# Per-image softmax-mixed 3x3 convolution of group-normalised input, with residual

A Trainium2 kernel in raw Bass, and a series of changes to it. Each change is traced through the code, then its result is given.

The kernel handles 32 images as 16 pairs, two images of 64 channels on 128 partitions. SyncE loads pairs into the four-slot ring `x_sb` and stores results. VectorE computes statistics, softmax logits, the mixed weights and most of the low fp16 parts, while ScalarE makes most of the high fp16 parts and empties all but the last region of `acc` into `o_sb`. GpSimd builds the constants and makes half of the low inputs for the first four pairs. TensorE sums three products per group (high by high, low weights by high inputs, high weights by low inputs) in three slots of two `acc` banks. All ordering between engines comes from semaphores whose cumulative counts are compared by `wait_ge`.

## The inputs

The reference program's inputs, by name, type and shape:

~~~text
x: float32 [32, 64, 56, 56]
L0_conv_weight: float32 [4, 64, 64, 3, 3]
L0_conv_bias: float32 [4, 64]
L0_conv_fc1_w: float32 [4, 64]
L0_conv_fc1_b: float32 [4]
L0_conv_fc2_w: float32 [4, 4]
L0_conv_fc2_b: float32 [4]
~~~

## The kernel

This version passes the check below.

~~~python
import concourse.bass as bass
from concourse import mybir
from concourse.alu_op_type import AluOpType as ALU
from contextlib import ExitStack
B, C, H, W, K, TAPS = 32, 64, 56, 56, 4, 9
PAIRS = B // 2
P = 2 * C
PIX = H * W
CENTRE = 4
REGION = H // 2
ROWS = 7
GROUPS = REGION // ROWS
GN = ROWS * W
HALF = REGION * W
SLOTS = 3
SPLIT = HALF + 2 * GN + W
LAST_ROWS = (8, 8, 7, 5)
TAP_ORDERS = ((4, 3, 5, 0, 1, 2, 6, 7, 8), (4, 3, 5, 6, 7, 8, 0, 1, 2))
CHUNK = 448
CHUNKS = PIX // CHUNK
PIECES = ((0, 2), (2, 4), (4, 6), (6, 7))
PIECE_OF = (0, 0, 1, 1, 2, 2, 3)
GATE = 1
XSCALE = 512.0
WLIMIT = 32768.0
EPS = 1e-5
ROOT_BITS = float(0x5F3759DF)
DOWN = 2.0 ** -40
FC1, BIAS, B1, FC2 = 0, K, 2 * K, 3 * K
SMALL = FC2 + K * (K + 1)
ONE, RANGE, WEIGHTS = K, K + 1, K + 2
SUMS = K + 2
TURNED = (2, 3, 0, 1)
X_RING = 4
WARM_PRODUCTS = (38, 8, 10, 5, 5, 4, 3)
EARLY = 4
GROUPED = 8
SUMS_AT = ((1, 2, 6), (1, 2, 2), (1, 2, 2), (1, 1, 8), (1, 0, 8), (1, 0, 1), (0, 2, 6), (0, 2, 4), (1, 0, 2))
SUMS_LATER = (1, 0, TAPS)
LED = 7
PART_ORDER = ((0, 0), (0, 1), (1, 0), (1, 1), (0, 2), (1, 2), (2, 0), (2, 1), (2, 2))
PARTS = tuple(slice(3 * row * C, 3 * (row + 1) * C) for row in (1, 0, 2))
def band(p, g, r):
    rows = LAST_ROWS if p == PAIRS - 1 else GROUPS * (ROWS,)
    at = sum(rows[:g])
    if r == 0:
        row = rows[-1] + at if g < GROUPS - 1 else 0
    else:
        row = REGION + at
    return row, rows[g], at * W
def mixed(p):
    return len(PARTS) * min(p + 1, EARLY) + (1 + p + 1 - EARLY if p >= EARLY else 0)
def mixtures(p):
    return len(PARTS) * min(p + 1, EARLY) + max(0, p + 1 - EARLY)
def shares(p, n=0):
    return n * K - max(0, n - 2) if p == 0 else K * (mixtures(p - 1) + n) - 1
def lows(p):
    return p + len(PARTS)
def dynamic_conv(nc, x, w_t, small, out):
    fp32, fp16 = mybir.dt.float32, mybir.dt.float16
    ACT, AX = mybir.ActivationFunctionType, mybir.AxisListType
    x_d = x.rearrange("(p i) c h w -> p (i c) (h w)", i=2)
    out_d = out.rearrange("(p i) c h w -> p (i c) (h w)", i=2)
    ctx = ExitStack()
    with ctx:
        def sb(name, shape, dt=fp32):
            return ctx.enter_context(nc.sbuf_tensor(name, shape, dt))
        def ps(name):
            return ctx.enter_context(nc.psum_tensor(name, [P, 512], fp32))
        def sem(name):
            return ctx.enter_context(nc.semaphore(name))
        x_sb = [sb(f"x{i}", [P, PIX]) for i in range(X_RING)]
        xh = [sb(f"xh{i}", [P, PIX], fp16) for i in range(2)]
        xl = [sb(f"xl{i}", [P, PIX], fp16) for i in range(2)]
        o_sb = [[sb(f"o{i}{r}", [P, HALF]) for r in range(2)] for i in range(2)]
        w_sb = sb("w_sb", [P, K, TAPS * C])
        mix = sb("mix", [P, TAPS * C])
        wh = [sb(f"wh{i}", [P, TAPS * C], fp16) for i in range(2)]
        wl = [sb(f"wl{i}", [P, TAPS * C], fp16) for i in range(2)]
        small_sb = sb("small_sb", [P, SMALL])
        ones = sb("ones", [P, P])
        scale = sb("scale", [P, P])
        eye = sb("eye", [P, C])
        half_power = sb("half_power", [P, 1])
        b1_part = sb("b1_part", [P, K])
        warm = sb("warm", [P, 1])
        wsquares = sb("wsquares", [P, 1])
        wnorms = sb("wnorms", [P, 1])
        wbound = sb("wbound", [P, 1])
        stats = sb("stats", [P, 2, CHUNKS * 6])
        own = sb("own", [P, 2])
        mv = sb("mv", [P, 2])
        guess = sb("guess", [P, 1])
        vhalf = sb("vhalf", [P, 1])
        square = sb("square", [P, 1])
        part_guess = sb("part_guess", [P, 1])
        series = sb("series", [P, 1])
        diff = sb("diff", [P, 1])
        newton = sb("newton", [P, 1])
        better = sb("better", [P, 1])
        rstd = sb("rstd", [P, 1])
        fdiff = sb("fdiff", [P, K])
        sums = sb("sums", [P, SUMS])
        prod = sb("prod", [P, K, K + 1])
        logit = sb("logit", [P, K])
        nmax = sb("nmax", [P, 1])
        ex = sb("ex", [P, K])
        exsum = sb("exsum", [P, 1])
        stdx = sb("stdx", [P, 1])
        rsum = sb("rsum", [P, 1])
        wrange = sb("wrange", [P, 1])
        bprod = sb("bprod", [P, K])
        bsum = sb("bsum", [P, 1])
        gm = [sb(f"gm{i}", [P, 1]) for i in range(2)]
        std = [sb(f"std{i}", [P, 1]) for i in range(2)]
        xsc = [sb(f"xsc{i}", [P, 1]) for i in range(2)]
        xof = [sb(f"xof{i}", [P, 1]) for i in range(2)]
        wsc = [sb(f"wsc{i}", [P, 1]) for i in range(2)]
        par = [sb(f"par{i}", [P, 2]) for i in range(2)]
        crossed = [sb(f"crossed{i}", [P, 2]) for i in range(2)]
        acc = [[ps(f"acc{t}{r}") for r in range(2)] for t in range(SLOTS)]
        tiny = [ps(f"tiny{m}") for m in range(2)]
        s_small = sem("s_small")
        s_weights = [sem(f"s_weights{n}") for n in range(2)]
        s_range = sem("s_range")
        s_std = sem("s_std")
        s_rstd = sem("s_rstd")
        s_const = sem("s_const")
        s_warm = sem("s_warm")
        s_wsquares = sem("s_wsquares")
        s_wnorms = sem("s_wnorms")
        x_piece = [sem(f"x_piece{n}") for n in range(len(PIECES))]
        x_in = [[sem(f"x_in{i}{n}") for n in range(2)] for i in range(X_RING)]
        dch = sem("dch")
        gch = sem("gch")
        s_chunk = sem("s_chunk")
        s_eps = sem("s_eps")
        s_stats = sem("s_stats")
        s_other = sem("s_other")
        s_sums = sem("s_sums")
        s_norm = sem("s_norm")
        s_fc1 = sem("s_fc1")
        s_bound = sem("s_bound")
        s_logit = sem("s_logit")
        s_wsc = sem("s_wsc")
        s_exp = sem("s_exp")
        s_part = sem("s_part")
        s_share = sem("s_share")
        s_bias = sem("s_bias")
        s_mix = sem("s_mix")
        s_wh = sem("s_wh")
        s_wl = sem("s_wl")
        s_xn = [sem(f"s_xn{half}") for half in range(2)]
        s_xh = [sem(f"s_xh{half}") for half in range(2)]
        s_quarter = [sem(f"s_quarter{n}") for n in range(4)]
        s_strip = sem("s_strip")
        s_scaled = sem("s_scaled")
        s_xl = [sem(f"s_xl{half}") for half in range(2)]
        s_xl_first = sem("s_xl_first")
        s_par = sem("s_par")
        s_outp = [sem(f"s_outp{i}") for i in range(2)]
        s_conv = sem("s_conv")
        s_res = sem("s_res")
        s_res_last = sem("s_res_last")
        stored = [[sem(f"stored{i}{r}") for r in range(2)] for i in range(2)]
        def rows_of(t, half):
            return t[:, half * HALF:(half + 1) * HALF]
        halves = (slice(0, C), slice(C, P))
        last_pair = PAIRS - 1
        def high_inputs_made(engine, p, half):
            if p < EARLY:
                for n in (2 * half, 2 * half + 1):
                    engine.wait_ge(s_quarter[n], p + 1)
            else:
                engine.wait_ge(s_xh[half], p - EARLY + 1)
        def upper_rows(p, g):
            row, rows, at = band(p, g, 0)
            return out_d[p][:, row * W:(row + rows) * W], o_sb[p % 2][0][:, at:at + rows * W]
        def lower_rows(p, m, g):
            row, rows, at = band(p, g, 1)
            return out_d[p][halves[m], row * W:(row + rows) * W], o_sb[p % 2][1][halves[1 - m], at:at + rows * W]
        block = ctx.enter_context(nc.Block())
        @block.sync
        def _(sp):
            def load_quarter(p, n):
                if p >= X_RING:
                    for half in range(2):
                        sp.wait_ge(s_xl[half], p - X_RING + 1)
                pixels = slice(n * HALF // 2, (n + 1) * HALF // 2)
                sp.dma_start(x_sb[p % X_RING][:, pixels], x_d[p, :, pixels]).then_inc(x_in[p % X_RING][n % 2], 16)
            def quarter_landed(p, n):
                sp.wait_ge(x_in[p % X_RING][n % 2], 32 * (p // X_RING - (p % X_RING == 0)) + 16 * (n // 2 + 1))
            def cross_params(p):
                i = p % 2
                sp.wait_ge(s_par, p + 1)
                for m in range(2):
                    sp.dma_start(crossed[i][halves[1 - m], :], par[i][halves[m], :]).then_inc(s_outp[i], 16)
            def store_group(p, g):
                i, n = p % 2, GROUPS * p + g
                sp.wait_ge(s_res, 2 * n + 1)
                sp.dma_start(*upper_rows(p, g)).then_inc(stored[i][0], 16)
                sp.wait_ge(s_res, 2 * n + 2)
                for m in range(2):
                    sp.dma_start(*lower_rows(p, m, g)).then_inc(stored[i][1], 16)
            for n, (first, end) in enumerate(PIECES):
                pixels = slice(first * CHUNK, end * CHUNK)
                sp.dma_start(x_sb[0][:, pixels], x_d[0, :, pixels]).then_inc(x_piece[n], 16)
            sp.wait_ge(x_piece[GATE], 16)
            for n, ks in enumerate((slice(0, 2), slice(2, K))):
                sp.dma_start(w_sb[:, ks, :], w_t[:, ks, :]).then_inc(s_weights[n], 16)
            sp.wait_ge(s_weights[0], 16)
            for n in range(4):
                load_quarter(1, n)
            cross_params(0)
            for p in range(2, X_RING):
                for n in range(4):
                    if n >= 2:
                        quarter_landed(p, n - 2)
                    else:
                        quarter_landed(p - 1, n + 2)
                    load_quarter(p, n)
            for p in range(PAIRS):
                for g in range(GROUPS if p < last_pair else GROUPS - 1):
                    store_group(p, g)
                    if g == 2 and p < last_pair:
                        cross_params(p + 1)
                    if p + X_RING < PAIRS and (p >= GROUPED or g == 2):
                        load_quarter(p + X_RING, 0 if p < GROUPED else g)
                if p < GROUPED:
                    for n in range(1, 4):
                        if n >= 2:
                            quarter_landed(p + X_RING, n - 2)
                        load_quarter(p + X_RING, n)
            i, g = last_pair % 2, GROUPS - 1
            sp.wait_ge(s_res, 2 * GROUPS * PAIRS - 1)
            sp.dma_start(*upper_rows(last_pair, g)).then_inc(stored[i][0], 16)
            sp.wait_ge(s_res_last, 1)
            sp.dma_start(*lower_rows(last_pair, 0, g)).then_inc(stored[i][1], 16)
            for i in range(2):
                for r in range(2):
                    sp.wait_ge(stored[i][r], 16 * (1 + r) * GROUPS * PAIRS // 2)
        @block.gpsimd
        def _(pool):
            nc.gpsimd.memset(ones[:], 1.0)
            nc.gpsimd.memset(half_power[:], 0.5)
            nc.gpsimd.memset(scale[:], 1.0 / DOWN / WLIMIT)
            nc.gpsimd.memset(sums[:], 1.0 / C)
            nc.gpsimd.memset(eye[:], 0.0).then_inc(s_const, 1)
            pool.wait_ge(s_const, 1)
            nc.gpsimd.affine_select(out=eye[:], in_=eye[:], compare_op=ALU.not_equal, fill=1.0, base=0,
                                    pattern=[[-1, C]], channel_multiplier=1).then_inc(s_const, 1)
            pool.wait_ge(s_const, 2)
            nc.gpsimd.affine_select(out=eye[:], in_=eye[:], compare_op=ALU.not_equal, fill=1.0, base=-C,
                                    pattern=[[-1, C]], channel_multiplier=1).then_inc(s_const, 1)
            pool.wait_ge(s_small, 16)
            nc.gpsimd.tensor_scalar(b1_part[:], small_sb[:, B1:B1 + K], 1.0 / C, None,
                                    ALU.mult).then_inc(s_const, 1)
            pool.wait_ge(s_const, 4)
            def second_low_inputs(p):
                pool.wait_ge(s_xn[1], p + 1)
                high_inputs_made(pool, p, 1)
                pool.wait_ge(s_xl[0], p + 1)
                if p >= 2:
                    pool.wait_ge(s_conv, 2 * GROUPS * (p - 1))
                i = p % 2
                for start, end, done in ((HALF, SPLIT, s_xl_first), (SPLIT, PIX, s_xl[1])):
                    nc.gpsimd.tensor_tensor(xl[i][:, start:end], x_sb[p][:, start:end], xh[i][:, start:end],
                                            ALU.subtract).then_inc(done, 1)
            pool.wait_ge(s_wsquares, 1)
            nc.gpsimd.tensor_tensor(wnorms[:], wsquares[:], half_power[:], ALU.pow).then_inc(s_wnorms, 1)
            for p in range(EARLY):
                second_low_inputs(p)
        @block.vector
        def _(dve):
            LINKS = 5
            def link(n, ins):
                ins.then_inc(dch, 1)
                dve.wait_ge(dch, n)
            swap = [n ^ 1 for n in range(32)]
            def chunk_stats(p, start=0, end=CHUNKS):
                for t in range(start, end):
                    if p == 0:
                        dve.wait_ge(x_piece[PIECE_OF[t]], 16)
                    elif t == start:
                        for n in range(2):
                            dve.wait_ge(x_in[p % X_RING][n], 32 * (p // X_RING + (p % X_RING != 0)))
                    if p >= 1 and t == 0:
                        dve.wait_ge(s_norm, p)
                    ins = nc.vector.bn_stats(stats[:, 0, 6 * t:6 * t + 6], x_sb[p % X_RING][:, t * CHUNK:(t + 1) * CHUNK])
                    if t == 0:
                        ins.then_inc(s_chunk, 1)
                    elif t == 2:
                        dve.wait_ge(s_chunk, p + 1)
                        nc.vector.tensor_scalar(stats[:, 0, 2:3], stats[:, 0, 2:3], EPS * PIX, None,
                                                ALU.add).then_inc(s_eps, 1)
                if end == CHUNKS:
                    ins.then_inc(s_stats, 1)
            def swap_last_stats(p):
                dve.wait_ge(s_stats, p + 1)
                dve.wait_ge(s_eps, p + 1)
                nc.vector.stream_shuffle(stats[:, 1, :], stats[:, 0, :], swap).then_inc(s_other, 1)
            def group_stats(p):
                tt, ts, stt = nc.vector.tensor_tensor, nc.vector.tensor_scalar, nc.vector.scalar_tensor_tensor
                n, i = 8 * p, p % 2
                def glink(n, ins):
                    ins.then_inc(gch, 1)
                    dve.wait_ge(gch, n)
                nc.vector.bn_aggr(own[:], stats[:, 0, :]).then_inc(gch, 1)
                dve.wait_ge(s_other, p + 1)
                glink(n + 2, nc.vector.bn_aggr(mv[:], stats[:].rearrange("p a b -> p (a b)")))
                var = mv[:, 1:2]
                ts(guess[:].bitcast(mybir.dt.int32), var.bitcast(mybir.dt.int32), -0.5, ROOT_BITS, ALU.mult,
                   ALU.add).then_inc(gch, 1)
                ts(vhalf[:], var, -0.5, None, ALU.mult)
                tt(diff[:], own[:, 0:1], mv[:, 0:1], ALU.subtract).then_inc(gch, 1)
                dve.wait_ge(gch, n + 4)
                stt(out=square[:], in0=guess[:], scalar=guess[:], in1=var, op0=ALU.mult, op1=ALU.mult).then_inc(gch, 1)
                ts(part_guess[:], guess[:], 0.375, None, ALU.mult)
                dve.wait_ge(gch, n + 5)
                stt(out=series[:], in0=square[:], scalar=-10.0 / 3.0, in1=square[:], op0=ALU.add,
                    op1=ALU.mult).then_inc(gch, 1)
                if p >= 2:
                    for half in range(2):
                        dve.wait_ge(s_xn[half], p - 1)
                ts(gm[i][:], mv[:, 0:1], 1.0, None, ALU.mult)
                dve.wait_ge(gch, n + 6)
                stt(out=better[:], in0=series[:], scalar=5.0, in1=part_guess[:], op0=ALU.add,
                    op1=ALU.mult).then_inc(gch, 1)
                if p == 0:
                    dve.wait_ge(s_const, 4)
                    dve.wait_ge(s_small, 16)
                ts(fdiff[:], small_sb[:, FC1:FC1 + K], diff[:], None, ALU.mult)
                dve.wait_ge(gch, n + 7)
                glink(n + 8, stt(out=newton[:], in0=better[:], scalar=better[:], in1=vhalf[:], op0=ALU.mult, op1=ALU.mult))
                stt(out=rstd[:], in0=newton[:], scalar=1.5, in1=better[:], op0=ALU.add, op1=ALU.mult).then_inc(s_rstd, 1)
                dve.wait_ge(s_rstd, p + 1)
                if p >= 1:
                    dve.wait_ge(s_fc1, 2 * p)
                deviation = dict(in0=var, scalar=1.0 / WLIMIT, in1=rstd[:], op0=ALU.mult, op1=ALU.mult)
                if p >= 1:
                    stt(out=std[i][:], **deviation).then_inc(s_std, 1)
                stt(out=sums[:, 0:K], in0=fdiff[:], scalar=rstd[:], in1=b1_part[:], op0=ALU.mult, op1=ALU.add)
                if p == 0:
                    stt(out=sums[:, RANGE:RANGE + 1], **deviation).then_inc(s_sums, 1)
                else:
                    dve.wait_ge(s_std, p)
                    dve.wait_ge(s_bound, 1)
                    tt(sums[:, RANGE:RANGE + 1], std[i][:], wbound[:], ALU.add).then_inc(s_sums, 1)
                ts(xsc[i][:], rstd[:], XSCALE, None, ALU.mult)
                ts(xof[i][:], mv[:, 0:1], -XSCALE, rstd[:], ALU.mult, ALU.mult).then_inc(s_norm, 1)
                if p == 0:
                    stt(out=std[0][:], **deviation)
                if 1 <= p < PAIRS - 1:
                    chunk_stats(p + 1, 0, 1)
            def logits(p):
                n = LINKS * p
                dve.wait_ge(s_fc1, 2 * (p + 1))
                fc2 = small_sb[:, FC2:SMALL].rearrange("p (j k) -> p j k", k=K + 1)
                link(n + 1, nc.vector.scalar_tensor_tensor(
                    out=prod[:], in0=tiny[p % 2][:, 0:K + 1].unsqueeze(1).to_broadcast([P, K, K + 1]), scalar=0.0,
                    in1=fc2, op0=ALU.max, op1=ALU.mult))
                link(n + 2, nc.vector.tensor_reduce(logit[:], prod[:], AX.X, ALU.add))
                nc.vector.tensor_reduce(nmax[:], logit[:], AX.X, ALU.max, negate=True).then_inc(s_logit, 1)
            def scale_step(p, k):
                n, i = LINKS * p, p % 2
                if k == 0:
                    nc.vector.tensor_reduce(exsum[:], ex[:], AX.X, ALU.add).then_inc(dch, 1)
                elif k == 1:
                    dve.wait_ge(dch, n + 3)
                    nc.vector.scalar_tensor_tensor(out=stdx[:], in0=std[i][:], scalar=WLIMIT, in1=exsum[:],
                                                   op0=ALU.mult, op1=ALU.mult).then_inc(dch, 1)
                    total = tiny[i][:, RANGE:RANGE + 1]
                    if p == 0:
                        dve.wait_ge(s_range, 1)
                        nc.vector.scalar_tensor_tensor(
                            out=wrange[:], in0=tiny[1][:, WEIGHTS:WEIGHTS + 1], scalar=total, in1=exsum[:],
                            op0=ALU.add, op1=ALU.mult).then_inc(dch, 1)
                    else:
                        nc.vector.tensor_scalar(wrange[:], total, exsum[:], None, ALU.mult).then_inc(dch, 1)
                elif k == 2:
                    dve.wait_ge(dch, n + 5)
                    nc.vector.reciprocal(wsc[i][:], wrange[:]).then_inc(s_wsc, 1)
            def share(p, k, part, done):
                columns = dict(out=mix[:, part], in0=w_sb[:, k, part])
                if done > shares(p):
                    dve.wait_ge(s_part, done)
                if k == 0:
                    ins = nc.vector.tensor_scalar(**columns, scalar1=ex[:, 0:1], scalar2=None, op0=ALU.mult)
                else:
                    ins = nc.vector.scalar_tensor_tensor(**columns, scalar=ex[:, k:k + 1], in1=mix[:, part],
                                                         op0=ALU.mult, op1=ALU.add)
                ins.then_inc(s_part, 1)
            def add_residual():
                centre = mix[:, CENTRE * C:(CENTRE + 1) * C]
                nc.vector.scalar_tensor_tensor(out=centre, in0=eye[:], scalar=stdx[:], in1=centre,
                                               op0=ALU.mult, op1=ALU.add).then_inc(s_mix, 1)
            def mixture(p):
                dve.wait_ge(s_exp, p + 1)
                dve.wait_ge(s_wh, mixed(p - 1))
                done = shares(p)
                for k in range(K):
                    share(p, k, slice(0, TAPS * C), done + k)
                    scale_step(p, k)
                    params_step(p, k)
                dve.wait_ge(s_part, done + K)
                add_residual()
            def last_quarter(p):
                i = p % 2
                dve.wait_ge(s_norm, p + 1)
                if p >= 2:
                    dve.wait_ge(s_conv, 2 * GROUPS * (p - 1))
                pixels = slice(3 * HALF // 2, PIX)
                nc.vector.tensor_scalar(xh[i][:, pixels], x_sb[p][:, pixels], xsc[i][:], xof[i][:], ALU.mult,
                                        ALU.add).then_inc(s_quarter[3], 1)
            def first_mixture():
                dve.wait_ge(s_exp, 1)
                part = PARTS[0]
                dve.wait_ge(s_weights[0], 16)
                share(0, 0, part, 0)
                scale_step(0, 0)
                share(0, 1, part, 1)
                scale_step(0, 1)
                dve.wait_ge(s_weights[1], 16)
                share(0, 2, part, 2)
                scale_step(0, 2)
                dve.wait_ge(s_part, 3)
                add_residual()
                dve.wait_ge(s_mix, 1)
                share(0, 3, part, 3)
                for n, part in enumerate(PARTS[1:], 1):
                    if n == 2:
                        dve.wait_ge(s_share, 1)
                    for k in range(n - 1, K):
                        share(0, k, part, shares(0, n) + k - (n - 1))
                        if k == n:
                            low_part(n - 1)
                        if n == 1:
                            params_step(0, k)
                normalise_first_quarter()
                low_part(2)
            def mixture_in_parts(p):
                dve.wait_ge(s_exp, p + 1)
                dve.wait_ge(s_wh, mixed(p - 1))
                for n, part in enumerate(PARTS):
                    if n == 2:
                        last_quarter(p)
                    done = shares(p, n)
                    for k in range(K):
                        share(p, k, part, done + k)
                        if n == 0:
                            scale_step(p, k)
                        elif n == 1:
                            params_step(p, k)
                    if n == 0:
                        dve.wait_ge(s_part, done + K)
                        add_residual()
            def low_part(n):
                dve.wait_ge(s_wh, n + 1)
                part = PARTS[n]
                nc.vector.scalar_tensor_tensor(out=wl[0][:, part], in0=mix[:, part], scalar=wsc[0][:], in1=wh[0][:, part],
                                               op0=ALU.mult, op1=ALU.subtract).then_inc(s_wl, 1)
            def weights_bound():
                dve.wait_ge(s_range, 1)
                nc.vector.tensor_scalar(wbound[:], tiny[1][:, WEIGHTS:WEIGHTS + 1], 1.0 / C, None,
                                        ALU.mult).then_inc(s_bound, 1)
            def low_weights(p):
                i = p % 2
                dve.wait_ge(s_wh, mixed(p))
                if p >= 2:
                    dve.wait_ge(s_conv, 2 * GROUPS * (p - 1))
                nc.vector.scalar_tensor_tensor(out=wl[i][:], in0=mix[:], scalar=wsc[i][:], in1=wh[i][:],
                                               op0=ALU.mult, op1=ALU.subtract).then_inc(s_wl, 1)
            def low_inputs(p, half):
                i = p % 2
                dve.wait_ge(s_xn[half], p + 1)
                high_inputs_made(dve, p, half)
                if p >= 2:
                    dve.wait_ge(s_conv, 2 * GROUPS * (p - 1))
                nc.vector.tensor_tensor(rows_of(xl[i], half), rows_of(x_sb[p % X_RING], half),
                                        rows_of(xh[i], half), ALU.subtract).then_inc(s_xl[half], 1)
            def normalise(p, half):
                high_inputs_made(dve, p, half)
                i = p % 2
                v = rows_of(x_sb[p % X_RING], half)
                nc.vector.tensor_scalar(v, v, xsc[i][:], xof[i][:], ALU.mult, ALU.add).then_inc(s_xn[half], 1)
            def params_step(p, k):
                n, i = LINKS * p, p % 2
                if k == 0:
                    if p >= 2:
                        dve.wait_ge(s_res, 2 * GROUPS * (p - 1))
                    total = tiny[i][:, RANGE:RANGE + 1]
                    if p == 0:
                        nc.vector.tensor_scalar(par[0][:, 0:1], tiny[1][:, WEIGHTS:WEIGHTS + 1], total, 1.0 / XSCALE,
                                                ALU.add, ALU.mult)
                    else:
                        nc.vector.tensor_scalar(par[i][:, 0:1], total, 1.0 / XSCALE, None, ALU.mult)
                    nc.vector.tensor_tensor(bprod[:], ex[:], small_sb[:, BIAS:BIAS + K], ALU.mult).then_inc(s_bias, 1)
                elif k == 1:
                    nc.vector.reciprocal(rsum[:], exsum[:])
                    dve.wait_ge(s_bias, 2 * p + 1)
                    nc.vector.tensor_reduce(bsum[:], bprod[:], AX.X, ALU.add).then_inc(s_bias, 1)
                elif k == 2:
                    dve.wait_ge(s_bias, 2 * p + 2)
                    nc.vector.tensor_scalar(par[i][:, 1:2], bsum[:], rsum[:], gm[i][:], ALU.mult,
                                            ALU.add).then_inc(s_par, 1)
            def normalise_first_quarter():
                dve.wait_ge(s_quarter[0], 1)
                v = x_sb[0][:, 0:HALF // 2]
                nc.vector.tensor_scalar(v, v, xsc[0][:], xof[0][:], ALU.mult, ALU.add).then_inc(s_scaled, 1)
            nc.vector.memset(warm[:], 0.0).then_inc(s_warm, 1)
            chunk_stats(0)
            swap_last_stats(0)
            group_stats(0)
            logits(0)
            first_mixture()
            weights_bound()
            chunk_stats(1, 0, 1)
            dve.wait_ge(s_scaled, 1)
            low_inputs(0, 0)
            chunk_stats(1, 1, CHUNKS)
            swap_last_stats(1)
            group_stats(1)
            for p in range(1, EARLY):
                logits(p)
                mixture_in_parts(p)
                normalise(p, 0)
                low_weights(p)
                low_inputs(p, 0)
                chunk_stats(p + 1, 1, CHUNKS)
                swap_last_stats(p + 1)
                group_stats(p + 1)
            for p in range(EARLY, PAIRS):
                logits(p)
                if p + 1 < PAIRS:
                    chunk_stats(p + 1, 1, 2)
                mixture(p)
                if p + 1 < PAIRS:
                    chunk_stats(p + 1, 2, 5)
                low_weights(p)
                if p <= LED:
                    normalise(p, 0)
                if p + 1 < PAIRS:
                    chunk_stats(p + 1, 5, CHUNKS)
                low_inputs(p, 0)
                low_inputs(p, 1)
                if p + 1 < PAIRS:
                    swap_last_stats(p + 1)
                    group_stats(p + 1)
            i, n = last_pair % 2, GROUPS * PAIRS - 1
            dve.wait_ge(s_outp[i], 32 * (last_pair // 2 + 1))
            dve.wait_ge(s_conv, 2 * n + 2)
            _, rows, at = band(last_pair, GROUPS - 1, 1)
            nc.vector.tensor_scalar(o_sb[i][1][:, at:HALF], acc[n % SLOTS][1][:, 0:rows * W], crossed[i][:, 0:1],
                                    crossed[i][:, 1:2], ALU.mult, ALU.add).then_inc(s_res_last, 1)
        @block.scalar
        def _(act):
            def normalise(p, half):
                i = p % 2
                act.wait_ge(s_xh[half], p - EARLY + 1)
                v = rows_of(x_sb[p % X_RING], half)
                nc.scalar.activation(v, v, ACT.Identity, bias=xof[i][:], scale=xsc[i][:]).then_inc(s_xn[half], 1)
            def normalise_quarter(p, n):
                i = p % 2
                act.wait_ge(s_quarter[n], p + 1)
                v = x_sb[p][:, n * HALF // 2:(n + 1) * HALF // 2]
                ins = nc.scalar.activation(v, v, ACT.Identity, bias=xof[i][:], scale=xsc[i][:])
                if n % 2 == 1:
                    ins.then_inc(s_xn[n // 2], 1)
            def high_quarter(p, n):
                i = p % 2
                act.wait_ge(s_norm, p + 1)
                if p >= 2:
                    act.wait_ge(s_conv, 2 * GROUPS * (p - 1))
                pixels = slice(n * HALF // 2, (n + 1) * HALF // 2)
                nc.scalar.activation(xh[i][:, pixels], x_sb[p][:, pixels], ACT.Identity,
                                     bias=xof[i][:], scale=xsc[i][:]).then_inc(s_quarter[n], 1)
            def first_high(first, end, done):
                act.wait_ge(s_norm, 1)
                pixels = slice(first * GN, end * GN)
                nc.scalar.activation(xh[0][:, pixels], x_sb[0][:, pixels], ACT.Identity,
                                     bias=xof[0][:], scale=xsc[0][:]).then_inc(done, 1)
            def high_from_x(p, half):
                i = p % 2
                act.wait_ge(s_norm, p + 1)
                if p >= 2:
                    act.wait_ge(s_conv, 2 * GROUPS * (p - 1))
                nc.scalar.activation(rows_of(xh[i], half), rows_of(x_sb[p % X_RING], half), ACT.Identity,
                                     bias=xof[i][:], scale=xsc[i][:]).then_inc(s_xh[half], 1)
            def high_weights(p):
                i = p % 2
                act.wait_ge(s_mix, p + 1)
                act.wait_ge(s_wsc, p + 1)
                if p >= 2:
                    act.wait_ge(s_conv, 2 * GROUPS * (p - 1))
                high, mixed_w = (t.rearrange("p (r n) -> p r n", r=3) for t in (wh[i], mix))
                for rows in (slice(1, 2), slice(0, 3, 2)) if p == EARLY else (slice(0, 3),):
                    nc.scalar.activation(high[:, rows], mixed_w[:, rows], ACT.Copy, scale=wsc[i][:]).then_inc(s_wh, 1)
            def high_weights_part(p, n):
                i = p % 2
                if n == 0:
                    act.wait_ge(s_mix, p + 1)
                    if p == 0:
                        act.wait_ge(s_part, K)
                    act.wait_ge(s_wsc, p + 1)
                    if p >= 2:
                        act.wait_ge(s_conv, 2 * GROUPS * (p - 1))
                else:
                    act.wait_ge(s_part, shares(p, n + 1))
                part = PARTS[n]
                nc.scalar.activation(wh[i][:, part], mix[:, part], ACT.Copy, scale=wsc[i][:]).then_inc(s_wh, 1)
            def first_share(n):
                act.wait_ge(s_exp, 1)
                nc.scalar.activation(mix[:, PARTS[n]], w_sb[:, 0, PARTS[n]], ACT.Copy,
                                     scale=ex[:, 0:1]).then_inc(s_share, 1)
            def squares():
                act.wait_ge(s_weights[0], 16)
                nc.scalar.activation(o_sb[0][0][:, 0:2 * TAPS * C], w_sb[:, 0:2, :].rearrange("p k n -> p (k n)"),
                                     ACT.Square, scale=DOWN, accum_out=wsquares[:]).then_inc(s_wsquares, 1)
            def exponentials(p):
                act.wait_ge(s_logit, p + 1)
                nc.scalar.activation(ex[:], logit[:], ACT.Exp, bias=nmax[:]).then_inc(s_exp, 1)
            def results(p, g, regions=range(2)):
                i, n = p % 2, GROUPS * p + g
                for r in regions:
                    if g == 0:
                        if r == 0:
                            act.wait_ge(s_par, p + 1)
                        else:
                            act.wait_ge(s_outp[i], 32 * (p // 2 + 1))
                        if p == 0:
                            act.wait_ge(s_wsquares, 1)
                        if p >= 2:
                            act.wait_ge(stored[i][r], 16 * (1 + r) * GROUPS * (p // 2))
                    act.wait_ge(s_conv, 2 * n + r + 1)
                    scales = (par, crossed)[r][i]
                    _, rows, at = band(p, g, r)
                    nc.scalar.activation(o_sb[i][r][:, at:at + rows * W], acc[n % SLOTS][r][:, 0:rows * W], ACT.Identity,
                                         bias=scales[:, 1:2], scale=scales[:, 0:1]).then_inc(s_res, 1)
            act.dma_start(small_sb[:], small).then_inc(s_small, 16)
            act.wait_ge(s_warm, 1)
            nc.scalar.activation(warm[:], warm[:], ACT.Exp)
            squares()
            first_high(1, 2, s_strip)
            exponentials(0)
            first_high(4, 5, s_strip)
            first_high(2, 4, s_quarter[1])
            first_high(5, 6, s_quarter[2])
            high_weights_part(0, 0)
            first_high(6, 8, s_quarter[3])
            first_high(0, 1, s_quarter[0])
            first_share(2)
            high_weights_part(0, 1)
            normalise_quarter(0, 1)
            high_weights_part(0, 2)
            normalise_quarter(0, 2)
            normalise_quarter(0, 3)
            for p in range(1, EARLY):
                results(p - 1, 0)
                results(p - 1, 1, (0,))
                high_quarter(p, 0)
                exponentials(p)
                results(p - 1, 1, (1,))
                high_quarter(p, 2)
                results(p - 1, 2)
                high_weights_part(p, 0)
                high_quarter(p, 1)
                high_weights_part(p, 1)
                results(p - 1, 3)
                high_weights_part(p, 2)
                normalise_quarter(p, 2)
                normalise_quarter(p, 3)
            results(3, 0)
            results(3, 1, (0,))
            exponentials(4)
            results(3, 1, (1,))
            high_from_x(4, 0)
            high_from_x(4, 1)
            high_weights(4)
            results(3, 2)
            results(3, 3)
            normalise(4, 1)
            for p in range(4, PAIRS):
                if p > LED:
                    results(p - 1, 3)
                if p + 1 < PAIRS:
                    if p < LED:
                        high_from_x(p + 1, 0)
                        exponentials(p + 1)
                        results(p, 0)
                        high_from_x(p + 1, 1)
                        results(p, 1)
                        high_weights(p + 1)
                        results(p, 2)
                        results(p, 3)
                        normalise(p + 1, 1)
                    else:
                        high_from_x(p + 1, 0)
                        exponentials(p + 1)
                        results(p, 0)
                        high_from_x(p + 1, 1)
                        high_weights(p + 1)
                        normalise(p + 1, 0)
                        results(p, 1)
                        normalise(p + 1, 1)
                        results(p, 2)
                else:
                    for g in range(GROUPS - 1):
                        results(p, g)
                    results(p, GROUPS - 1, (0,))
                    act.wait_ge(s_res_last, 1)
                    act.dma_start(*lower_rows(p, 1, GROUPS - 1)).then_inc(stored[p % 2][1], 16)
        @block.tensor
        def _(pe):
            def image_sums(p):
                pe.wait_ge(s_sums, p + 1)
                if p >= 2:
                    pe.wait_ge(s_par, p - 1)
                for m in range(2):
                    nc.tensor.matmul(tiny[p % 2][halves[m], 0:SUMS], ones[halves[m], 0:C], sums[halves[m], :],
                                     start=True, stop=True).then_inc(s_fc1, 1)
            def first_range():
                pe.wait_ge(s_wnorms, 1)
                nc.tensor.matmul(tiny[1][:, WEIGHTS:WEIGHTS + 1], scale[:], wnorms[:],
                                 start=True, stop=True).then_inc(s_range, 1)
            def keep_warm(n):
                for _ in range(WARM_PRODUCTS[n]):
                    nc.tensor.matmul(acc[SLOTS - 1][0][:, 0:2 * P], ones[:].bitcast(fp16)[:, 0:P],
                                     ones[:].bitcast(fp16), start=True, stop=True)
            def products(p, g, weights, inputs, steps=range(TAPS), start=False, stop=False):
                i, n = p % 2, GROUPS * p + g
                for step in steps:
                    for r in range(2):
                        for m in range(2):
                            tap = TAP_ORDERS[r if g == GROUPS - 1 else 0][step]
                            kh, kw = tap // 3, tap % 3
                            row, rows, _ = band(p, g, r)
                            r0 = row + kh - 1
                            top, bottom = max(0, -r0), min(rows, H - r0)
                            left, right = max(0, 1 - kw), min(W, W + 1 - kw)
                            pixels = acc[n % SLOTS][r][halves[m ^ r], 0:rows * W].rearrange("p (r c) -> p r c", c=W)
                            window = inputs[i].rearrange("p (r c) -> p r c", c=W)[
                                halves[m], r0 + top:r0 + bottom, left + kw - 1:right + kw - 1]
                            ins = nc.tensor.matmul(pixels[:, top:bottom, left:right],
                                                   weights[i][halves[m], tap * C:(tap + 1) * C], window,
                                                   start=start and step == 0, stop=stop and step == TAPS - 1)
                        if stop and step == TAPS - 1:
                            ins.then_inc(s_conv, 1)
            def high(p, g, steps=range(TAPS)):
                products(p, g, wh, xh, steps, start=True)
            def low(p, g, kind):
                weights, inputs = (wl, wh)[kind], (xh, xl)[kind]
                at = SUMS_AT[p] if p < len(SUMS_AT) else SUMS_LATER
                if at[:2] == (kind, g) and p + 1 < PAIRS:
                    products(p, g, weights, inputs, range(at[2]), stop=kind == 1)
                    image_sums(p + 1)
                    products(p, g, weights, inputs, range(at[2], TAPS), stop=kind == 1)
                else:
                    products(p, g, weights, inputs, stop=kind == 1)
            def slot_free(p, g):
                n = GROUPS * p + g
                if n >= SLOTS:
                    pe.wait_ge(s_res, 2 * (n - SLOTS + 1))
            pe.wait_ge(s_const, 1)
            keep_warm(0)
            pe.wait_ge(x_piece[len(PIECES) - 1], 16)
            keep_warm(1)
            pe.wait_ge(s_stats, 1)
            keep_warm(2)
            image_sums(0)
            keep_warm(3)
            first_range()
            keep_warm(4)
            pe.wait_ge(s_exp, 1)
            keep_warm(5)
            pe.wait_ge(s_part, K - 1)
            keep_warm(6)
            for n in range(len(PARTS)):
                steps = range(3 * n, 3 * n + 3)
                pe.wait_ge(s_wh, n + 1)
                for g in range(SLOTS):
                    if (n, g) == (0, 0):
                        pe.wait_ge(s_strip, 2)
                    elif (n, g) == (0, 1):
                        pe.wait_ge(s_quarter[1], 1)
                        pe.wait_ge(s_quarter[2], 1)
                    elif (n, g) == (0, 2):
                        pe.wait_ge(s_quarter[3], 1)
                    elif (n, g) == (1, 0):
                        pe.wait_ge(s_quarter[0], 1)
                    high(0, g, steps)
                pe.wait_ge(s_wl, n + 1)
                for g in range(SLOTS):
                    products(0, g, wl, xh, steps)
            for p in range(GROUPED):
                for n, g in PART_ORDER if 1 <= p < EARLY else ():
                    if n == 0:
                        slot_free(p, g)
                    if g == 0:
                        pe.wait_ge(s_wh, mixed(p - 1) + n + 1)
                    if (n, g) == (0, 0):
                        pe.wait_ge(s_quarter[0], p + 1)
                        pe.wait_ge(s_quarter[2], p + 1)
                    elif (n, g) == (0, 1):
                        pe.wait_ge(s_quarter[1], p + 1)
                    elif (n, g) == (0, 2):
                        pe.wait_ge(s_quarter[3], p + 1)
                    high(p, g, range(3 * n, 3 * n + 3))
                if p >= EARLY:
                    pe.wait_ge(s_wh, max(mixed(p) - 1, mixed(p - 1) + 1))
                    for half in range(2):
                        high_inputs_made(pe, p, half)
                    for g in range(SLOTS):
                        slot_free(p, g)
                        if (p, g) == (EARLY, 0):
                            high(p, g, range(3))
                            pe.wait_ge(s_wh, mixed(p))
                            high(p, g, range(3, TAPS))
                        else:
                            high(p, g)
                if p >= 1:
                    pe.wait_ge(s_wl, lows(p))
                    for g in range(SLOTS):
                        low(p, g, 0)
                pe.wait_ge(s_xl[0], p + 1)
                pe.wait_ge(*((s_xl_first, p + 1) if p < EARLY else (s_xl[1], p + 1)))
                for g in range(SLOTS):
                    if g == 2:
                        pe.wait_ge(s_xl[1], p + 1)
                    low(p, g, 1)
                g = GROUPS - 1
                slot_free(p, g)
                high(p, g)
                low(p, g, 0)
                low(p, g, 1)
            p = GROUPED
            pe.wait_ge(s_wh, mixed(p))
            for half in range(2):
                high_inputs_made(pe, p, half)
            for first in range(0, GROUPS, 2):
                for g in (first, first + 1):
                    slot_free(p, g)
                    high(p, g)
                    pe.wait_ge(s_wl, lows(p))
                    low(p, g, 0)
                for g in (first, first + 1):
                    for half in range(2):
                        pe.wait_ge(s_xl[half], p + 1)
                    low(p, g, 1)
            for p in range(GROUPED + 1, PAIRS):
                pe.wait_ge(s_wh, mixed(p))
                for half in range(2):
                    high_inputs_made(pe, p, half)
                for g in range(GROUPS):
                    slot_free(p, g)
                    high(p, g)
                    if g == 0:
                        pe.wait_ge(s_wl, lows(p))
                    low(p, g, 0)
                    if g == 0:
                        for half in range(2):
                            pe.wait_ge(s_xl[half], p + 1)
                    low(p, g, 1)
def kernel(x, L0_conv_weight, L0_conv_bias, L0_conv_fc1_w, L0_conv_fc1_b, L0_conv_fc2_w, L0_conv_fc2_b):
    import numpy as np
    import concourse.bacc as bacc
    from concourse.bass_utils import run_bass_kernel_spmd
    w = np.asarray(L0_conv_weight).reshape(K, C, C, TAPS)
    fc2 = np.concatenate([np.asarray(L0_conv_fc2_w), np.asarray(L0_conv_fc2_b)[:, None]], axis=1)
    bias = np.asarray(L0_conv_bias).T
    w = w.transpose(2, 0, 3, 1).reshape(C, K, TAPS * C)
    turned = list(TURNED)
    arrays = {
        "x": np.ascontiguousarray(x),
        "w_t": np.concatenate([w, w[:, turned]], axis=0),
        "small": np.ascontiguousarray(np.concatenate([
            np.tile(np.asarray(L0_conv_fc1_w).T, (2, 1)),
            np.concatenate([bias, bias[:, turned]], axis=0),
            np.tile(np.asarray(L0_conv_fc1_b)[None], (P, 1)),
            np.concatenate([np.tile(rows.reshape(1, K * (K + 1)), (C, 1)) for rows in (fc2, fc2[turned])], axis=0),
        ], axis=1)),
    }
    nc = bacc.Bacc("TRN2", target_bir_lowering=False, num_devices=1)
    ins = [nc.dram_tensor(n, a.shape, mybir.dt.from_np(a.dtype), kind="ExternalInput").ap()
           for n, a in arrays.items()]
    out = nc.dram_tensor("out", (B, C, H, W), mybir.dt.float32, kind="ExternalOutput").ap()
    dynamic_conv(nc, *ins, out)
    r = run_bass_kernel_spmd(nc, [arrays], core_ids=[0])
    return r.results[0]["out"]
~~~

## The check

Each version is built for the chip and then run in the instruction-level simulator with its race detector on. The run must end, and the outputs must be finite and agree with the reference within bounds. A version can fail by a data race (a PSUM bank conflict among them), a semaphore race, a deadlock, NaN or inf, wrong values, a read of memory that it has not written, or a refusal by the build. The simulator fills memory that was never written with NaN and refuses most reads of bytes that still belong to an earlier tile.

## Change 1, to the kernel above

~~~diff
--- before.py
+++ after.py
@@ -130,11 +130,12 @@
         s_wsquares = sem("s_wsquares")
         s_wnorms = sem("s_wnorms")
         x_piece = [sem(f"x_piece{n}") for n in range(len(PIECES))]
-        x_in = [[sem(f"x_in{i}{n}") for n in range(2)] for i in range(X_RING)]
+        x_in = [sem(f"x_in{i}") for i in range(X_RING)]
         dch = sem("dch")
         gch = sem("gch")
         s_chunk = sem("s_chunk")
         s_eps = sem("s_eps")
+        s_most = sem("s_most")
         s_stats = sem("s_stats")
         s_other = sem("s_other")
         s_sums = sem("s_sums")
@@ -182,14 +183,14 @@
         block = ctx.enter_context(nc.Block())
         @block.sync
         def _(sp):
+            def first_load(p, half):
+                pixels = slice(half * HALF, (half + 1) * HALF)
+                sp.dma_start(x_sb[p][:, pixels], x_d[p, :, pixels]).then_inc(x_in[p], 16)
             def load_quarter(p, n):
-                if p >= X_RING:
-                    for half in range(2):
-                        sp.wait_ge(s_xl[half], p - X_RING + 1)
+                for half in range(2):
+                    sp.wait_ge(s_xl[half], p - X_RING + 1)
                 pixels = slice(n * HALF // 2, (n + 1) * HALF // 2)
-                sp.dma_start(x_sb[p % X_RING][:, pixels], x_d[p, :, pixels]).then_inc(x_in[p % X_RING][n % 2], 16)
-            def quarter_landed(p, n):
-                sp.wait_ge(x_in[p % X_RING][n % 2], 32 * (p // X_RING - (p % X_RING == 0)) + 16 * (n // 2 + 1))
+                sp.dma_start(x_sb[p % X_RING][:, pixels], x_d[p, :, pixels]).then_inc(x_in[p % X_RING], 16)
             def cross_params(p):
                 i = p % 2
                 sp.wait_ge(s_par, p + 1)
@@ -209,28 +210,17 @@
             for n, ks in enumerate((slice(0, 2), slice(2, K))):
                 sp.dma_start(w_sb[:, ks, :], w_t[:, ks, :]).then_inc(s_weights[n], 16)
             sp.wait_ge(s_weights[0], 16)
-            for n in range(4):
-                load_quarter(1, n)
+            for p in range(1, X_RING):
+                for half in range(2):
+                    first_load(p, half)
             cross_params(0)
-            for p in range(2, X_RING):
-                for n in range(4):
-                    if n >= 2:
-                        quarter_landed(p, n - 2)
-                    else:
-                        quarter_landed(p - 1, n + 2)
-                    load_quarter(p, n)
             for p in range(PAIRS):
                 for g in range(GROUPS if p < last_pair else GROUPS - 1):
                     store_group(p, g)
                     if g == 2 and p < last_pair:
                         cross_params(p + 1)
-                    if p + X_RING < PAIRS and (p >= GROUPED or g == 2):
-                        load_quarter(p + X_RING, 0 if p < GROUPED else g)
-                if p < GROUPED:
-                    for n in range(1, 4):
-                        if n >= 2:
-                            quarter_landed(p + X_RING, n - 2)
-                        load_quarter(p + X_RING, n)
+                    if p + X_RING < PAIRS:
+                        load_quarter(p + X_RING, g)
             i, g = last_pair % 2, GROUPS - 1
             sp.wait_ge(s_res, 2 * GROUPS * PAIRS - 1)
             sp.dma_start(*upper_rows(last_pair, g)).then_inc(stored[i][0], 16)
@@ -277,15 +267,21 @@
                 ins.then_inc(dch, 1)
                 dve.wait_ge(dch, n)
             swap = [n ^ 1 for n in range(32)]
+            def swap_stats(p, first, end):
+                columns = slice(6 * first, 6 * end)
+                return nc.vector.stream_shuffle(stats[:, 1, columns], stats[:, 0, columns], swap)
             def chunk_stats(p, start=0, end=CHUNKS):
                 for t in range(start, end):
                     if p == 0:
                         dve.wait_ge(x_piece[PIECE_OF[t]], 16)
                     elif t == start:
-                        for n in range(2):
-                            dve.wait_ge(x_in[p % X_RING][n], 32 * (p // X_RING + (p % X_RING != 0)))
+                        dve.wait_ge(x_in[p % X_RING], 64 * (p // X_RING) + 32 * (p % X_RING != 0))
                     if p >= 1 and t == 0:
                         dve.wait_ge(s_norm, p)
+                    if p == 0 and t == CHUNKS - 1:
+                        dve.wait_ge(s_most, 1)
+                        dve.wait_ge(s_eps, 1)
+                        swap_stats(0, 0, CHUNKS - 1).then_inc(s_other, 1)
                     ins = nc.vector.bn_stats(stats[:, 0, 6 * t:6 * t + 6], x_sb[p % X_RING][:, t * CHUNK:(t + 1) * CHUNK])
                     if t == 0:
                         ins.then_inc(s_chunk, 1)
@@ -293,12 +289,15 @@
                         dve.wait_ge(s_chunk, p + 1)
                         nc.vector.tensor_scalar(stats[:, 0, 2:3], stats[:, 0, 2:3], EPS * PIX, None,
                                                 ALU.add).then_inc(s_eps, 1)
+                    elif p == 0 and t == CHUNKS - 2:
+                        ins.then_inc(s_most, 1)
                 if end == CHUNKS:
                     ins.then_inc(s_stats, 1)
             def swap_last_stats(p):
                 dve.wait_ge(s_stats, p + 1)
-                dve.wait_ge(s_eps, p + 1)
-                nc.vector.stream_shuffle(stats[:, 1, :], stats[:, 0, :], swap).then_inc(s_other, 1)
+                if p >= 1:
+                    dve.wait_ge(s_eps, p + 1)
+                swap_stats(p, CHUNKS - 1 if p == 0 else 0, CHUNKS).then_inc(s_other, 1)
             def group_stats(p):
                 tt, ts, stt = nc.vector.tensor_tensor, nc.vector.tensor_scalar, nc.vector.scalar_tensor_tensor
                 n, i = 8 * p, p % 2
@@ -306,7 +305,7 @@
                     ins.then_inc(gch, 1)
                     dve.wait_ge(gch, n)
                 nc.vector.bn_aggr(own[:], stats[:, 0, :]).then_inc(gch, 1)
-                dve.wait_ge(s_other, p + 1)
+                dve.wait_ge(s_other, p + 2)
                 glink(n + 2, nc.vector.bn_aggr(mv[:], stats[:].rearrange("p a b -> p (a b)")))
                 var = mv[:, 1:2]
                 ts(guess[:].bitcast(mybir.dt.int32), var.bitcast(mybir.dt.int32), -0.5, ROOT_BITS, ALU.mult,
~~~

This change merges each slot's two x_in semaphores into one, loads pairs 1 to 3 in unpaced halves and later pairs one quarter per group, and splits pair 0's statistics swap in two. Two things are to be checked: whether chunk_stats's wait on x_in equals the total of every load into that slot so far, and whether s_other at p + 2 covers every write of stats[:, 1, :] that bn_aggr reads.

`first_load` gives `x_in[p]` two increments of 16 for pairs 1 to 3, and `load_quarter` gives `x_in[p % X_RING]` four of 16 for pairs 4 to 15; pair 0 arrives through `x_piece`. Slot 0 totals 64, 128 and 192 at pairs 4, 8 and 12. Slot 1 totals 32, 96, 160 and 224 at pairs 1, 5, 9 and 13. `64 * (p // X_RING) + 32 * (p % X_RING != 0)` yields the same numbers. A refill waits for both `s_xl` halves of the pair it replaces, so no later DMA can stand in for a missing one.

Pair 0's first shuffle writes columns 0 to 35 of `stats[:, 1, :]` behind `s_most` 1, set by the `bn_stats` of t 5, and `s_eps` 1, set by the edit of column 2. VectorE's queue is strict FIFO, so t 0 to 4 came earlier. The second shuffle writes columns 36 to 41 behind `s_stats` 1. Both raise `s_other`, making 2. Each later pair adds one shuffle of all 42 columns, making p + 2. The wait therefore needs every shuffle issued so far.

Verdict: it passes the check.

Result: the version passed the check.

## Change 2, to the kernel above

~~~diff
--- before.py
+++ after.py
@@ -224,13 +224,8 @@
                     store_group(p, g)
                     if g == 2 and p < last_pair:
                         cross_params(p + 1)
-                    if p + X_RING < PAIRS and (p >= GROUPED or g == 2):
-                        load_quarter(p + X_RING, 0 if p < GROUPED else g)
-                if p < GROUPED:
-                    for n in range(1, 4):
-                        if n >= 2:
-                            quarter_landed(p + X_RING, n - 2)
-                        load_quarter(p + X_RING, n)
+                    if p + X_RING < PAIRS:
+                        load_quarter(p + X_RING, g)
             i, g = last_pair % 2, GROUPS - 1
             sp.wait_ge(s_res, 2 * GROUPS * PAIRS - 1)
             sp.dma_start(*upper_rows(last_pair, g)).then_inc(stored[i][0], 16)
~~~

This change issues load_quarter(p + X_RING, g) after each group's store for every pair, dropping the separate schedule and the quarter_landed waits for pairs below GROUPED. Two things are to be checked: whether s_xl in load_quarter covers the last reads of the x_sb slot being refilled, and whether chunk_stats's waits on x_in require all four quarters when two share a semaphore in flight.

Pair p's slot is read by `bn_stats`, by the operations that make `xh`, by the in-place normalising, and last by the subtraction that makes `xl`. That subtraction waits for `s_xn` and `high_inputs_made`, and raises `s_xl[0]` and `s_xl[1]` once per pair. `load_quarter(p + X_RING, g)` waits for both at p + 1, so all reads of the slot are over. This wait now stands before the stores of groups 1 to 3 of pair p. Group 0's store waits for `s_res`, and so for an `s_conv` that TensorE raises behind `s_xl[0]` and, from pair 4 on, `s_xl[1]` at p + 1. For pairs 0 to 3 it stands behind `s_xl[0]` and `s_xl_first`, and GpSimd's remaining subtraction has no further wait, so no circle forms.

Quarters 0 and 2 each add 16 to the slot's first `x_in` semaphore, quarters 1 and 3 to its second, so each gains 32 per pair. The totals are 32 at pair 4, 64 at pair 5 and 128 at pair 15. `32 * (p // X_RING + (p % X_RING != 0))` asks for these on both semaphores. With two quarters in flight on one semaphore, only their full sum passes the wait.

Verdict: it passes the check.

Result: the version passed the check.

## Change 3, to the kernel above

~~~diff
--- before.py
+++ after.py
@@ -130,7 +130,7 @@
         s_wsquares = sem("s_wsquares")
         s_wnorms = sem("s_wnorms")
         x_piece = [sem(f"x_piece{n}") for n in range(len(PIECES))]
-        x_in = [[sem(f"x_in{i}{n}") for n in range(2)] for i in range(X_RING)]
+        x_in = [sem(f"x_in{i}") for i in range(X_RING)]
         dch = sem("dch")
         gch = sem("gch")
         s_chunk = sem("s_chunk")
@@ -187,9 +187,9 @@
                     for half in range(2):
                         sp.wait_ge(s_xl[half], p - X_RING + 1)
                 pixels = slice(n * HALF // 2, (n + 1) * HALF // 2)
-                sp.dma_start(x_sb[p % X_RING][:, pixels], x_d[p, :, pixels]).then_inc(x_in[p % X_RING][n % 2], 16)
+                sp.dma_start(x_sb[p % X_RING][:, pixels], x_d[p, :, pixels]).then_inc(x_in[p % X_RING], 16)
             def quarter_landed(p, n):
-                sp.wait_ge(x_in[p % X_RING][n % 2], 32 * (p // X_RING - (p % X_RING == 0)) + 16 * (n // 2 + 1))
+                sp.wait_ge(x_in[p % X_RING], 64 * (p // X_RING - (p % X_RING == 0)) + 16 * (n + 1))
             def cross_params(p):
                 i = p % 2
                 sp.wait_ge(s_par, p + 1)
@@ -282,8 +282,7 @@
                     if p == 0:
                         dve.wait_ge(x_piece[PIECE_OF[t]], 16)
                     elif t == start:
-                        for n in range(2):
-                            dve.wait_ge(x_in[p % X_RING][n], 32 * (p // X_RING + (p % X_RING != 0)))
+                        dve.wait_ge(x_in[p % X_RING], 64 * (p // X_RING + (p % X_RING != 0)))
                     if p >= 1 and t == 0:
                         dve.wait_ge(s_norm, p)
                     ins = nc.vector.bn_stats(stats[:, 0, 6 * t:6 * t + 6], x_sb[p % X_RING][:, t * CHUNK:(t + 1) * CHUNK])
~~~

This change replaces the two x_in semaphores of each slot with one that all four quarter loads increment, and rescales the waits in quarter_landed and chunk_stats. Two things are to be checked: whether chunk_stats's multiple of 64 equals the slot's total once its pair has fully landed, and whether quarter_landed's count on x_in can be reached only by the completion of quarter n and those before it.

Each of a pair's four `load_quarter` calls adds 16 to `x_in[p % X_RING]`, 64 per pair. `64 * (p // X_RING + (p % X_RING != 0))` asks for 64 at pair 1, 64 at pair 4 and 128 at pair 5. Those are the slots' totals once the pairs have landed, so the wait in `chunk_stats` holds.

SyncE issues `load_quarter(1, n)` for n 0 to 3 with no wait on `x_in[1]` between them, then `cross_params(0)`, whose `s_par` comes from pair 0. At p 2, n 0 it calls `quarter_landed(1, 2)`, which waits for 16 * (2 + 1) = 48 while 64 are in flight. Quarters 0, 1 and 2 make 48; so do 0, 1 and 3, without quarter 2. The Trainium skill's page "DMA: Bandwidth & Descriptors" states that an intermediate count does not tell which bytes have landed. The wait is thus a semaphore race. `quarter_landed(2, 0)` has the same fault but stands later in the stream. A chip would lose only the pacing of loads, since data is read behind the full totals.

Verdict: it fails with a semaphore race.

Result: the version failed with a semaphore race.

~~~text
SemaphoreRace: SP (I-68) waits for semaphore $115 x_in1 >= 48, which can be met by SP (I-60) (incremented it to 16), SP (I-61) (incremented it to 32), SP (I-62) (incremented it to 48) and also by SP (I-61) (incremented it to 32), SP (I-62) (incremented it to 48), SP (I-63) (incremented it to 64): on hardware the wait may pass after either.
~~~

## Change 4, to the kernel above

~~~diff
--- before.py
+++ after.py
@@ -427,15 +427,18 @@
                 add_residual()
                 dve.wait_ge(s_mix, 1)
                 share(0, 3, part, 3)
-                for n, part in enumerate(PARTS[1:], 1):
-                    if n == 2:
-                        dve.wait_ge(s_share, 1)
-                    for k in range(n - 1, K):
-                        share(0, k, part, shares(0, n) + k - (n - 1))
-                        if k == n:
-                            low_part(n - 1)
-                        if n == 1:
-                            params_step(0, k)
+                part = PARTS[1]
+                for k in range(K):
+                    share(0, k, part, K + k)
+                    if k == 1:
+                        low_part(0)
+                    params_step(0, k)
+                part = PARTS[2]
+                dve.wait_ge(s_share, 1)
+                for k in range(1, K):
+                    share(0, k, part, 2 * K + k - 1)
+                    if k == 2:
+                        low_part(1)
                 normalise_first_quarter()
                 low_part(2)
             def mixture_in_parts(p):
@@ -461,7 +464,7 @@
                                                op0=ALU.mult, op1=ALU.subtract).then_inc(s_wl, 1)
             def weights_bound():
                 dve.wait_ge(s_range, 1)
-                nc.vector.tensor_scalar(wbound[:], tiny[1][:, WEIGHTS:WEIGHTS + 1], 1.0 / C, None,
+                nc.vector.tensor_scalar(wbound[:], tiny[0][:, WEIGHTS:WEIGHTS + 1], 1.0 / C, None,
                                         ALU.mult).then_inc(s_bound, 1)
             def low_weights(p):
                 i = p % 2
@@ -490,7 +493,7 @@
                         dve.wait_ge(s_res, 2 * GROUPS * (p - 1))
                     total = tiny[i][:, RANGE:RANGE + 1]
                     if p == 0:
-                        nc.vector.tensor_scalar(par[0][:, 0:1], tiny[1][:, WEIGHTS:WEIGHTS + 1], total, 1.0 / XSCALE,
+                        nc.vector.tensor_scalar(par[0][:, 0:1], tiny[0][:, WEIGHTS:WEIGHTS + 1], total, 1.0 / XSCALE,
                                                 ALU.add, ALU.mult)
                     else:
                         nc.vector.tensor_scalar(par[i][:, 0:1], total, 1.0 / XSCALE, None, ALU.mult)
@@ -514,10 +517,9 @@
             logits(0)
             first_mixture()
             weights_bound()
-            chunk_stats(1, 0, 1)
             dve.wait_ge(s_scaled, 1)
             low_inputs(0, 0)
-            chunk_stats(1, 1, CHUNKS)
+            chunk_stats(1)
             swap_last_stats(1)
             group_stats(1)
             for p in range(1, EARLY):
~~~

This change unrolls the later parts of first_mixture, reads the WEIGHTS column from tiny[0] in weights_bound and params_step, and runs chunk_stats(1) whole after low_inputs(0, 0). Two things are to be checked: whether tiny[0][:, WEIGHTS:WEIGHTS + 1] holds the product of first_range when it is read, and whether the done counts passed to share match the increments of s_part.

`first_range` still writes `tiny[1][:, WEIGHTS:WEIGHTS + 1]`, and `s_range` counts that product. `image_sums(0)` writes `tiny[0][halves[m], 0:SUMS]` for both halves. `SUMS` is K + 2 = 6, so columns 0 to 5 are filled, while `WEIGHTS` is also 6, so the column now read is the next one. `params_step(0, 0)`, reached in the k 0 trip over `PARTS[1]`, reads column 6 of `tiny[0]` before any product has written it. `weights_bound` has the same fault, but it runs after `first_mixture`, so the read in `params_step` is met first. On a chip, `par[0]` would be formed from leftover PSUM contents.

The shares of `PARTS[0]` bring `s_part` to 4. Those of `PARTS[1]` ask for 4, 5, 6 and 7 and bring it to 8. For `PARTS[2]`, k 0 comes from ScalarE under `s_share`, and k 1 to 3 ask for 8, 9 and 10, ending at 11. ScalarE's waits of `shares(0, 2)` = 8 and `shares(0, 3)` = 11 agree. The counts hold; the unwritten column decides.

Verdict: it reads memory that it has not written, or goes out of bounds.

Result: the version read memory that it had not written, or went out of bounds.

~~~text
RuntimeError: Attempt to read data for psum tensor tiny0 (id: 7) accessed memory that's uninitialized
~~~

## Change 5, on top of change 1

~~~diff
--- before.py
+++ after.py
@@ -295,9 +295,8 @@
                     ins.then_inc(s_stats, 1)
             def swap_last_stats(p):
                 dve.wait_ge(s_stats, p + 1)
-                if p >= 1:
-                    dve.wait_ge(s_eps, p + 1)
-                swap_stats(p, CHUNKS - 1 if p == 0 else 0, CHUNKS).then_inc(s_other, 1)
+                dve.wait_ge(s_eps, p + 1)
+                nc.vector.stream_shuffle(stats[:, 1, :], stats[:, 0, :], swap).then_inc(s_other, 1)
             def group_stats(p):
                 tt, ts, stt = nc.vector.tensor_tensor, nc.vector.tensor_scalar, nc.vector.scalar_tensor_tensor
                 n, i = 8 * p, p % 2
@@ -305,7 +304,7 @@
                     ins.then_inc(gch, 1)
                     dve.wait_ge(gch, n)
                 nc.vector.bn_aggr(own[:], stats[:, 0, :]).then_inc(gch, 1)
-                dve.wait_ge(s_other, p + 2)
+                dve.wait_ge(s_other, p + 1)
                 glink(n + 2, nc.vector.bn_aggr(mv[:], stats[:].rearrange("p a b -> p (a b)")))
                 var = mv[:, 1:2]
                 ts(guess[:].bitcast(mybir.dt.int32), var.bitcast(mybir.dt.int32), -0.5, ROOT_BITS, ALU.mult,
~~~

This change makes swap_last_stats shuffle all of stats[:, 0, :] for every pair after waiting on s_eps, and lowers group_stats's wait on s_other to p + 1; chunk_stats is untouched. Two things are to be checked: whether pair 0's two shuffles write their common columns of stats[:, 1, :] in a safe order, and whether s_other at p + 1 implies that pair p's full shuffle has completed.

For pair 0, `chunk_stats` still issues `swap_stats(0, 0, CHUNKS - 1)`, which writes columns 0 to 35 of `stats[:, 1, :]`. `swap_last_stats(0)` then writes columns 0 to 41 behind `s_stats` 1, raised by the `bn_stats` of t 6. That instruction follows the first shuffle on a strict FIFO queue, and columns 0 to 35 of the source do not change in between. The two writes are in a safe order.

`s_other` rises to 1 at the first shuffle and to 2 at the full one. `dve.wait_ge(s_other, p + 1)` in `group_stats(0)` asks for 1, which the first shuffle alone supplies. `bn_aggr(mv[:], ...)` then reads all 84 columns of `stats` with no wait on the full shuffle, a data race. Later pairs are short by one as well. The Trainium skill's page "VectorE: DVE Perf Modes" states that queue order does not make such a read safe. It also measured that one operation between removes the stale read, and `bn_aggr(own[:], ...)` stands there, so what breaks is the detector's rule that a semaphore order the read.

Verdict: it fails with a data race.

Result: the version failed with a data race.

~~~text
RaceCondition: Single-core race (core 0)
READ(stats) without proper synchronization with prior op WRITE(stats) which is DVE instruction #11, but this READ is only synchronized with DVE instructions through #10.
Prior Instruction I-651 : DVE StreamShuffle wait:S[s_eps]>=1 out=[dt.float32@stats_set+42:[[84, 128], [1, 42]]] in=[dt.float32@stats_set:[[84, 128], [1, 42]]] mask=(1, 0, 3, 2, 5, 4, 7, 6, 9, 8, 11, 10, 13, 12, 15, 14, 17, 16, 19, 18, 21, 20, 23, 22, 25, 24, 27, 26, 29, 28, 31, 30)  update:S[s_other]++1
Current Instruction I-654 : DVE BNStatsAggregate wait:S[s_other]>=1 out=[dt.float32@mv_set:[[2, 128], [1, 2]]] in=[dt.float32@stats_set:[[84, 128], [1, 84]]]  update:S[gch]++1
~~~
